# A change to a kernel

A Trainium2 kernel in Tile for eight cores. Each change is traced through the code before it is run; then its result is given, and at the end why.

## The inputs

From the reference program:

~~~python
kernel_name = 'mk_xattn_ffn_d1_seqx_r8_da9ce2'
~~~

The reference program's inputs, by name, type and shape, before any split over the cores:

~~~text
x: bfloat16 [16, 64, 128]
ctx_1024: bfloat16 [16, 64, 128]
L0_xattn_igate_kernel: bfloat16 [384, 8]
L0_xattn_igate_bias: bfloat16 [8]
L0_xattn_fgate_kernel: bfloat16 [384, 8]
L0_xattn_fgate_bias: bfloat16 [8]
L0_xattn_outnorm_weight: bfloat16 [8, 16]
L0_ffn_g1: bfloat16 [128]
L0_ffn_be1: bfloat16 [128]
L0_ffn_mix_w: bfloat16 [128, 128]
L0_ffn_mix_b: bfloat16 [128]
L0_ffn_g2: bfloat16 [128]
L0_ffn_be2: bfloat16 [128]
L0_ffn_router_w: bfloat16 [128, 8]
L0_ffn_w1: bfloat16 [8, 128, 512]
L0_ffn_b1: bfloat16 [8, 512]
L0_ffn_w2: bfloat16 [8, 512, 128]
L0_ffn_b2: bfloat16 [8, 128]
~~~

## The kernel

This version passes the check below.

~~~python
import numpy as np
from concourse import mybir
F32 = mybir.dt.float32
F16 = mybir.dt.float16
BF = mybir.dt.bfloat16
A = mybir.AluOpType
ACT = mybir.ActivationFunctionType
ENG = mybir.EngineType
X = mybir.AxisListType.X
EPS = 1e-5
def input_shard_spec():
    c = ("core_a", "core_b", "hbm")
    return {"x": (c, None, None), "ctx_1024": (c, None, None)}
def _const32():
    return np.concatenate([np.eye(128) - 1.0 / 128, np.full((128, 1), 1.0 / 128)], 1).astype(np.float32)
def _const16():
    k = np.arange(128)
    same_b = k[:, None] // 64 == k[None] // 64
    lsel = -((k[:, None, None] % 64 == np.arange(8)[None, :, None]) & same_b[:, None, :]).astype(np.float16)
    return lsel.reshape(128, -1)
def kernel(tc, ins, outs):
    nc = tc.nc
    out = outs[0]
    ins = {k: a[tuple([slice(None)] * len(a.shape))] for k, a in ins.items()}
    v, s, g, t = nc.vector, nc.scalar, nc.gpsimd, nc.tensor
    NB, S, E = 2, 64, 128
    H, DH = 8, 16
    NE, FF = 8, 512
    P = "L0_ffn_"
    n32j = nc.inline_tensor(_const32(), name="pack32j")
    n16 = nc.inline_tensor(_const16(), name="pack16")
    B2 = [slice(0, 64), slice(64, 128)]
    with (
        tc.sbuf_pool(name="const", bufs=1) as cp,
        tc.sbuf_pool(name="work", bufs=1) as wp,
        tc.sbuf_pool(name="hbuf", bufs=1) as hp,
        tc.psum_pool(name="banks", bufs=1) as qp,
    ):
        def ct(name, shape, dt=F32):
            return cp.tile(shape, dt, name=name)
        def wt(name, shape, dt=F32):
            return wp.tile(shape, dt, name=name)
        psum = qp.tile([128, 8, 512], F32, name="psum")
        def ps(bank, shape):
            if len(shape) == 2:
                return psum[:, bank, 0:shape[1]]
            return psum[:, bank, 0:shape[1] * shape[2]].rearrange("p (a b) -> p a b", a=shape[1])
        xs = wt("xs", [128, E], BF)
        cx = wt("cx", [128, E], BF)
        wg = ct("wg", [128, 2, 3, H], BF)
        bg = ct("bg", [128, 2, H], BF)
        tri_t = ct("tri", [128, 128])
        id_t = ct("id32", [128, 128])
        tri, id32 = tri_t[:], id_t[:]
        k16 = ct("k16", [128, 1024], F16)
        lsel = k16[:].rearrange("p (h t) -> p h t", h=H)
        jm_t = ct("jm", [128, E + 1])
        jm = jm_t[:]
        epsA = ct("epsA", [128, 1])
        msk = ct("msk", [128, S], BF)
        onw = ct("onw", [128, H, DH], BF)
        mixw = ct("mixw", [128, E], BF)
        cols = ct("cols", [128, 3], BF)
        be2c = ct("be2c", [128, 1], BF)
        w1 = ct("w1", [128, NE, FF], BF)
        w2 = ct("w2", [128, NE, 4, E], BF)
        b1r = ct("b1r", [128, FF], BF)
        kmb = ct("kmb", [128, H], BF)
        b1z = ct("b1z", [128, FF], BF)
        rw = ct("rw", [128, NE], BF)
        b2r = ct("b2r", [128, E], BF)
        idb = ct("idb", [128, 128], BF)
        jnk = ct("jnk", [128, 8])
        rwh = ct("rwh", [128, NE], BF)
        neg = ct("neg", [128, S])
        cmh = ct("cmh", [128, 128], F16)
        mh = ct("mh", [128, 1])
        vb = wt("vb", [128, NB, H, 34], BF)
        jb = ct("jb", [128, 128], BF)
        idh = ct("idh", [128, 128], F16)
        fi = wt("fi", [128, 2, 64])
        sp = wt("sp", [128, 64])
        sq = wt("sq", [128, H, DH + 1])
        x3x = wt("x3x", [128, E + 1])
        x3c = x3x[:, 0:E]
        g2r = ct("g2r", [128, E], BF)
        dbe = ct("dbe", [128, 128], BF)
        one = ct("one", [128, 128], BF)
        with tc.manual_schedule(engines={ENG.PE, ENG.Activation, ENG.DVE, ENG.Pool, ENG.SP}):
            v.memset(b1z[:], 0.0)
            v.memset(idb[:], 0.0)
            v.memset(b1r[:], 0.0)
            nc.sync.dma_start(out=xs[:], in_=ins["x"].rearrange("b s e -> (b s) e"))
            s.dma_start(out=cx[:], in_=ins["ctx_1024"].rearrange("b s e -> (b s) e"))
            nc.sync.dma_start(out=wg[:, 0], in_=ins["L0_xattn_fgate_kernel"].rearrange("(c p) h -> p c h", p=128))
            nc.sync.dma_start(out=wg[:, 1], in_=ins["L0_xattn_igate_kernel"].rearrange("(c p) h -> p c h", p=128))
            nc.sync.dma_start(out=bg[:, 0], in_=ins["L0_xattn_fgate_bias"].partition_broadcast(128))
            nc.sync.dma_start(out=k16[:], in_=n16[:, :])
            nc.sync.dma_start(out=bg[:, 1], in_=ins["L0_xattn_igate_bias"].partition_broadcast(128))
            nc.sync.dma_start(out=onw[:], in_=ins["L0_xattn_outnorm_weight"].partition_broadcast(128))
            nc.sync.dma_start(out=jm, in_=n32j[:, :])
            nc.sync.dma_start(out=mixw[:], in_=ins[P + "mix_w"])
            for j, k in enumerate(["g1", "be1", "mix_b"]):
                nc.sync.dma_start(out=cols[:, j:j + 1], in_=ins[P + k].unsqueeze(1))
            nc.sync.dma_start(out=be2c[:], in_=ins[P + "be2"].unsqueeze(1))
            nc.sync.dma_start(out=g2r[:], in_=ins[P + "g2"].partition_broadcast(128))
            nc.sync.dma_start(out=b1r[0:NE], in_=ins[P + "b1"])
            nc.sync.dma_start(out=rw[:], in_=ins[P + "router_w"])
            sts = {nm: wt(nm + "_st", [128, n]) for nm, n in (("x0", 9), ("x2", 15))}
            for st, n in zip(sts.values(), (6, 12)):
                v.memset(st[:, n:n + 2], 0.0)
                v.memset(st[:, n + 2:n + 3], E * EPS)
            v.memset(sq[:, :, DH:DH + 1], 1e-12)
            wz = b1z[:]
            def warm(tile, n, w=128):
                for _ in range(n):
                    t.matmul(tile[:, 0:w], lhsT=wz[:, 0:128], rhs=wz[:, 0:w], start=True, stop=True, skip_group_check=True)
            wp0 = ps(4, [128, 512])
            warm(wp0, 4, 512)
            g.affine_select(out=idb[:], in_=idb[:], compare_op=A.not_equal, fill=1.0, base=0,
                            pattern=[[-1, 128]], channel_multiplier=1)
            v.memset(kmb[:], 0.25)
            v.memset(id32, 0.0)
            v.memset(tri, 1.0)
            v.memset(msk[:], 0.0)
            g.affine_select(out=kmb[:], in_=kmb[:], compare_op=A.is_ge, fill=0.0, base=0,
                            pattern=[[-DH, H]], channel_multiplier=1)
            g.affine_select(out=kmb[:], in_=kmb[:], compare_op=A.is_ge, fill=0.0, base=DH - 1,
                            pattern=[[DH, H]], channel_multiplier=-1)
            for b in range(NB):
                g.affine_select(out=msk[B2[b]], in_=msk[B2[b]], compare_op=A.is_ge, fill=-30000.0, base=0,
                                pattern=[[1, S]], channel_multiplier=-1)
            g.affine_select(out=tri, in_=tri, compare_op=A.is_ge, fill=0.0, base=0,
                            pattern=[[1, 128]], channel_multiplier=-1)
            g.affine_select(out=id32, in_=id32, compare_op=A.not_equal, fill=1.0, base=0,
                            pattern=[[-1, 128]], channel_multiplier=1)
            v.memset(jnk[:], 1.0)
            s.activation(out=jnk[:, 0:1], in_=jnk[:, 7:8], func=ACT.Softplus)
            v.memset(mh[:], -0.5)
            v.memset(epsA[:], EPS * EPS / (1.0 + EPS))
            v.memset(vb[:], 0.0)
            v.memset(fi[:], 0.0)
            v.memset(sp[:], 0.0)
            v.memset(neg[:], -3.0e38)
            for b in range(NB):
                v.memset(vb[B2[b], b, :, 32:33], 1.0)
                v.memset(vb[B2[b], b, :, 33:34], -1.0)
            v.memset(b2r[:], 0.0)
            nc.sync.dma_start(out=b2r[0:NE], in_=ins[P + "b2"])
            for q_ in range(2):
                es = slice(4 * q_, 4 * q_ + 4)
                nc.sync.dma_start(out=w1[:, es], in_=ins[P + "w1"][es].rearrange("e d f -> d e f"))
                nc.sync.dma_start(out=w2[:, es], in_=ins[P + "w2"][es].rearrange("e (p c) d -> p e c d", c=4))
            v.tensor_scalar(out=jb[:], in0=idb[:], scalar1=-1.0 / 128, scalar2=None, op0=A.add)
            def stats(src, nm):
                mv = wt(nm + "_mv", [128, 2])
                st = sts[nm]
                v.bn_stats(out=st[:, 0:6], in_=src)
                v.bn_aggr(out=mv[:], in_=st[:])
                return mv
            px = ps(0, [128, 128])
            t.matmul(px, lhsT=xs[:], rhs=idb[:], start=True, stop=True)
            xT = wt("xT", [128, 128], BF)
            s.copy(xT[:], px[:])
            mv0 = stats(xs[:], "x0")
            v.memset(tri_t[0:64, 64:128], 0.0)
            rs0 = wt("rs0", [128, 1])
            g.tensor_tensor(out=rs0[:], in0=mv0[:, 1:2], in1=mh[:], op=A.pow)
            warm(wp0, 3)
            warm(wp0, 1, 64)
            pk = ps(1, [128, 128])
            t.matmul(pk, lhsT=cx[:], rhs=idb[:], start=True, stop=True)
            kT = wt("kT", [128, 128], BF)
            s.copy(kT[:], pk[:])
            c3 = cx[:].rearrange("p (h d) -> p h d", h=H)
            vs = wt("vs", [128, H])
            cg = [wt("cg0", [128, H]), wt("cg1", [128, H])]
            wc = ct("wc", [128, 2, H], F16)
            q = wt("q", [128, E], F16)
            def values(b):
                v.scalar_tensor_tensor(out=vb[B2[b], b, :, 0:16], scalar=-1.0 / DH, op0=A.mult, op1=A.add,
                                       in0=vs[B2[b]].unsqueeze(2).to_broadcast([64, H, DH]), in1=c3[B2[b]])
            NA = 4
            halves = ((0, NA), (NA, H - NA))
            pas = [ps(5, [128, NA, S]), ps(6, [128, H - NA, S])]
            def mask(k):
                t.matmul(pas[k][:], lhsT=idb[:], rhs=msk[:].unsqueeze(1).to_broadcast([128, halves[k][1], S]), start=True,
                         stop=False, skip_group_check=True)
            pws = [ps(2, [128, H]), ps(3, [128, H])]
            pgx = [ps(2, [128, H]), ps(3, [128, H])]
            def gate_w(k):
                t.matmul(pws[k][:], lhsT=jb[:], rhs=wg[:, k, 0], start=True, stop=True)
                v.tensor_copy(wc[:, k], pws[k][:])
            pcg = [ps(7, [128, H]), ps(1, [128, H])]
            def gate_c(k):
                t.matmul(pcg[k], lhsT=kT[:], rhs=wg[:, k, 1], start=True, stop=False)
                t.matmul(pcg[k], lhsT=kT[:], rhs=wg[:, k, 2], start=False, stop=True)
            def gate(k):
                v.scalar_tensor_tensor(out=fi[:, k, 0:H], in0=pgx[k][:], scalar=rs0[:], in1=cg[k][:], op0=A.mult, op1=A.add)
            v.tensor_reduce(out=vs[:], in_=c3, axis=X, op=A.add)
            gate_w(0)
            warm(wp0, 2)
            warm(wp0, 1, 64)
            gate_w(1)
            t.matmul(pgx[0][:], lhsT=xT[:], rhs=wc[:, 0], start=True, stop=True)
            gate_c(0)
            gate_c(1)
            s.copy(cg[1][:], pcg[1])
            v.scalar_tensor_tensor(out=cg[0][:], in0=pgx[0], scalar=rs0[:], in1=bg[:, 0], op0=A.mult, op1=A.add)
            values(0)
            v.tensor_tensor(out=fi[:, 0, 0:H], in0=pcg[0], in1=cg[0][:], op=A.add)
            s.activation(out=sp[:, 0:H], in_=fi[:, 0, 0:H], func=ACT.Softplus, scale=-1.0)
            s.preload_act_table_set("natural_log_exp_and_others")
            warm(wp0, 2)
            t.matmul(pgx[1][:], lhsT=xT[:], rhs=wc[:, 1], start=True, stop=True)
            gate(1)
            mask(0)
            mask(1)
            warm(wp0, 2, 64)
            v.tensor_scalar(out=q[:], in0=xs[:], scalar1=mv0[:, 0:1], scalar2=rs0[:], op0=A.subtract, op1=A.mult)
            values(1)
            v.tensor_copy(idh[:].rearrange("p (k a b) -> p k a b", k=2, a=16), idb[:].rearrange("p (a k b) -> p k a b", k=2, a=16))
            psc = [ps(7, [128, NA, S]), ps(1, [128, H - NA, S])]
            pga = ps(0, [128, S])
            for b in range(NB):
                t.matmul(pga[B2[b]], lhsT=fi[:, 1], rhs=id32[:, B2[b]], start=True, stop=False)
            for b in range(NB):
                t.matmul(pga[B2[b]], lhsT=sp[:], rhs=tri[:, B2[b]], start=False, stop=True)
            m1 = wt("m1", [128, S], BF)
            v.tensor_tensor_scan(out=m1[:], data0=pga[:], data1=neg[:], initial=-3.0e38, op0=A.max, op1=A.max)
            pat = ps(2, [128, H])
            t.matmul(pat[:], lhsT=tri, rhs=sp[:, 0:H], start=True, stop=True)
            pq = ps(1, [128, 128])
            t.matmul(pq[:], lhsT=q[:], rhs=idb[:], start=True, stop=True)
            qT = wt("qT", [128, 128], F16)
            at = wt("at", [128, H])
            v.tensor_tensor(out=at[:], in0=pat[:], in1=fi[:, 1, 0:H], op=A.add)
            v.tensor_copy(qT[:], pq[:])
            ahl = wt("ahl", [128, 2, H - NA], BF)
            v.tensor_copy(ahl[:, 0], at[:, NA:H])
            ncs = wt("ncs", [128, H])
            v.tensor_tensor(out=ncs[:], in0=pat[:], in1=bg[:, 1], op=A.subtract)
            v.tensor_tensor(out=ahl[:, 1], in0=at[:, NA:H], in1=ahl[:, 0], op=A.subtract)
            g1s = ct("g1s", [128, 1])
            v.tensor_scalar(out=g1s[:], in0=cols[:, 0:1], scalar1=float((1.0 + EPS) ** -0.5), scalar2=None, op0=A.mult)
            for pa, (h0, n) in zip(pas, halves):
                for h in range(n):
                    t.matmul(pa[:, h], lhsT=lsel[:, h0 + h], rhs=m1[:], start=False, stop=True, skip_group_check=True)
            pn = ps(3, [128, H])
            for b in range(NB):
                t.matmul(pn[B2[b]], lhsT=m1[:], rhs=lsel[:, :, 64 * b], start=True, stop=True, skip_group_check=True)
            ncm = wt("ncm", [128, H])
            v.tensor_tensor(out=ncm[:], in0=pn[:], in1=ncs[:], op=A.add)
            kblk = wt("kblk", [128, H, 128], BF)
            g.tensor_tensor(out=kblk[:], in0=kT[:].unsqueeze(1).to_broadcast([128, H, 128]),
                            in1=kmb[:].unsqueeze(2).to_broadcast([128, H, 128]), op=A.mult)
            for b in range(NB):
                g.tensor_tensor(out=vb[B2[b], b, :, 16:32], in0=vb[B2[b], b, :, 0:16], in1=onw[B2[b]], op=A.mult)
            def scores(k):
                h0, n = halves[k]
                for h in range(n):
                    for b in range(NB):
                        t.matmul(psc[k][B2[b], h], lhsT=kblk[:, h0 + h, B2[b]], rhs=qT[:, B2[b]], start=True, stop=True,
                                 skip_group_check=True)
            scores(0)
            for k in range(2):
                t.matmul(pas[1][:], lhsT=idb[:], rhs=ahl[:, k].unsqueeze(2).to_broadcast([128, H - NA, S]),
                         start=False, stop=True, skip_group_check=True)
            scores(1)
            ex = wt("ex", [128, H, S])
            cT = wt("cT", [128, H, S], F16)
            en = psum[:, 3:5, 0:76].rearrange("p k (h c) -> p k h c", c=DH + 3)[:, :, :, DH + 2]
            for h in range(NA):
                s.activation(out=ex[:, h], in_=pas[0][:, h], func=ACT.Exp, bias=at[:, h:h + 1])
            s.activation(out=ex[:, NA:H], in_=pas[1][:], func=ACT.Exp)
            s.activation(out=en, in_=ncm[:].rearrange("p (k h) -> p k h", k=2), func=ACT.Exp)
            t1 = ct("t1", [128, E])
            g.tensor_tensor(out=t1[:], in0=id32, in1=mixw[:], op=A.add)
            jg = ct("jg", [128, E + 1])
            def weigh(k, h0, h1):
                v.tensor_tensor(out=cT[:, h0:h1], in0=psc[k][:, h0 - 4 * k:h1 - 4 * k], in1=ex[:, h0:h1], op=A.mult)
            v.tensor_copy(jg[:, E:E + 1], cols[:, 1:2])
            v.tensor_scalar(out=jg[:, 0:E], in0=jm[:, 0:E], scalar1=g1s[:], scalar2=None, op0=A.mult)
            weigh(0, 0, 2)
            weigh(0, 2, NA)
            weigh(1, NA, H)
            groups = ((0, 4), (4, 8))
            phA = [ps(2, [128, 4, DH]), ps(6, [128, 4, DH])]
            phB = [ps(3, [128, 4, DH + 3]), ps(4, [128, 4, DH + 3])]
            pA1 = ps(0, [128, E + 1])
            px2 = ps(2, [128, 128])
            ssq, den, nx, n2, ldh, rh = (wt(nm, [128, H]) for nm in ("ssq", "den", "nx", "n2", "ldh", "rh"))
            a1t = ct("a1t", [128, E])
            rc = ct("rc", [128, 1])
            ya = wt("ya", [128, H, DH], F16)
            x2 = wt("x2", [128, E], F16)
            def values_out(k, h0, h1):
                for dst, c0, c1 in ((phA[k], 0, DH), (phB[k], DH, 2 * DH + 2)):
                    for h in range(h0, h1):
                        for b in range(NB):
                            t.matmul(dst[B2[b], h % 4, 0:c1 - c0], lhsT=cT[:, h], rhs=vb[:, b, h, c0:c1], start=True, stop=True,
                                     skip_group_check=True)
            def square(k):
                hs = slice(*groups[k])
                s.activation(out=sq[:, hs, 0:DH], in_=phA[k], func=ACT.Square, scale=250.0)
            def norm(k):
                hs = slice(*groups[k])
                v.tensor_reduce(out=nx[:, hs], in_=phB[k][:, :, DH:DH + 3], axis=X, op=A.max)
            def sum_sq(k):
                hs = slice(*groups[k])
                v.tensor_reduce(out=ssq[:, hs], in_=sq[:, hs], axis=X, op=A.add)
            def norm_sq(k):
                hs = slice(*groups[k])
                v.scalar_tensor_tensor(out=n2[:, hs], in0=nx[:, hs], scalar=2e-6, in1=nx[:, hs], op0=A.add, op1=A.mult)
            def total(k):
                hs = slice(*groups[k])
                v.tensor_tensor(out=den[:, hs], in0=n2[:, hs], in1=ssq[:, hs], op=A.add)
            def log(k):
                hs = slice(*groups[k])
                s.activation(out=ldh[:, hs], in_=den[:, hs], func=ACT.Ln, scale=1e-6)
            def root(k):
                hs = slice(*groups[k])
                s.activation(out=rh[:, hs], in_=ldh[:, hs], func=ACT.Exp, scale=-0.5)
            def heads_out(k):
                hs = slice(*groups[k])
                v.tensor_tensor(out=ya[:, hs], in0=phB[k][:, :, 0:DH], in1=rh[:, hs].unsqueeze(2).to_broadcast([128, 4, DH]), op=A.mult)
            def residual(k):
                hs, es = slice(*groups[k]), slice(64 * k, 64 * k + 64)
                v.tensor_tensor(out=x2[:, es], in0=ya[:, hs].rearrange("p h d -> p (h d)"), in1=xs[:, es], op=A.add)
            def moments(k):
                v.bn_stats(out=sts["x2"][:, 6 * k:6 * k + 6], in_=x2[:, 64 * k:64 * k + 64])
            t.matmul(pA1[:], lhsT=t1[:], rhs=jg[:], start=True, stop=True)
            s.copy(a1t[:], pA1[:, 0:E])
            values_out(0, 0, 2)
            values_out(0, 2, 4)
            values_out(1, 4, 8)
            v.tensor_tensor(out=rc[:], in0=pA1[:, E:E + 1], in1=cols[:, 2:3], op=A.add)
            square(0)
            square(1)
            norm(0)
            sum_sq(0)
            norm_sq(0)
            norm(1)
            total(0)
            sum_sq(1)
            norm_sq(1)
            total(1)
            pgj = [ps(1, [128, E + 1]), ps(0, [128, E + 1])]
            t.matmul(pgj[0], lhsT=a1t[:], rhs=jm, start=True, stop=True)
            t.matmul(pgj[1], lhsT=rc[:].to_broadcast([128, 128]), rhs=jm, start=True, stop=True)
            gj = ct("gj", [128, E + 1], F16)
            crow = ct("crow", [128, E + 1])
            log(0)
            s.copy(gj[:], pgj[0])
            root(0)
            log(1)
            root(1)
            s.copy(crow[:], pgj[1])
            t.matmul(px2[:], lhsT=xs[:], rhs=idb[:], start=True, stop=False)
            g.tensor_scalar(out=rwh[:], in0=rw[:], scalar1=0.5, scalar2=None, op0=A.mult)
            g.tensor_tensor(out=dbe[:], in0=idb[:], in1=be2c[:].to_broadcast([128, 128]), op=A.mult)
            p1s = {}
            PB = (5, 6, 7, 0, 1, 2, 3, 4)
            def pbank(e, bank):
                p1s[e] = ps(bank, [128, 512])
            pbank(0, 5)
            v.memset(x3x[:, E:E + 1], (E * EPS) ** 0.5)
            heads_out(0)
            v.memset(one[:], 1.0)
            residual(0)
            heads_out(1)
            moments(0)
            residual(1)
            v.memset(cmh[:], 0.0)
            moments(1)
            warm(p1s[0], 2, 512)
            def bias1(e, cs=(0, 1, 2, 3)):
                for c in cs:
                    t.matmul(p1s[e][:, 128 * c:128 * c + 128], lhsT=b1r[:, c::4], rhs=idb[:, e:e + 1].to_broadcast([128, 128]),
                             start=(c == cs[0]), stop=False, skip_group_check=True)
            t.matmul(px2[:], lhsT=ya[:].rearrange("p h d -> p (h d)"), rhs=idb[:], start=False, stop=True)
            warm(p1s[0], 4)
            x2T = wt("x2T", [128, 128], F16)
            s.copy(x2T[:], px2[:])
            mv2 = wt("x2_mv", [128, 2])
            v.bn_aggr(out=mv2[:], in_=sts["x2"][:])
            vr2 = wt("vr2", [128, 2])
            v.bn_aggr(out=vr2[:], in_=sts["x2"][:, 0:12])
            pp = ps(3, [128, E + 1])
            t.matmul(pp[:], lhsT=x2T[:], rhs=gj[:], start=True, stop=True)
            for e in range(5):
                if e:
                    pbank(e, PB[e])
                bias1(e)
            pbank(5, PB[5])
            pbank(6, PB[6])
            pbank(7, PB[7])
            bias1(7, (2, 3))
            ldz = wt("ldz", [128, 1])
            s.activation(out=ldz[:], in_=mv2[:, 1:2], func=ACT.Ln)
            rsz = wt("rsz", [128, 1])
            s.activation(out=rsz[:], in_=ldz[:], func=ACT.Exp, scale=-0.5)
            ld2 = wt("ld2", [128, 1])
            s.activation(out=ld2[:], in_=vr2[:, 1:2], func=ACT.Ln, bias=epsA[:])
            rs2 = wt("rs2", [128, 1])
            s.activation(out=rs2[:], in_=ld2[:], func=ACT.Exp, scale=-0.5)
            x2c = wt("x2c", [128, E], F16)
            v.tensor_scalar(out=x2c[:], in0=x2[:], scalar1=mv2[:, 0:1], scalar2=None, op0=A.subtract)
            zc = wt("zc", [128, E])
            v.scalar_tensor_tensor(out=zc[:], in0=x2c[:], scalar=rsz[:], in1=crow[:, 0:E], op0=A.mult, op1=A.add)
            v.scalar_tensor_tensor(out=x3c[:, 0:E], in0=pp[:, 0:E], scalar=rs2[:], in1=zc[:], op0=A.mult, op1=A.add)
            xsq = wt("xsq", [128, E + 1])
            ss3 = wt("ss3", [128, 1])
            v.scalar_tensor_tensor(out=xsq[:], in0=x3x[:], scalar=1.0, in1=x3x[:], op0=A.mult, op1=A.mult, accum_out=ss3[:])
            ld3 = wt("ld3", [128, 1])
            s.activation(out=ld3[:], in_=ss3[:], func=ACT.Ln, scale=1.0 / E)
            rs3 = wt("rs3", [128, 1])
            s.activation(out=rs3[:], in_=ld3[:], func=ACT.Exp, scale=-0.5)
            s.preload_act_table_set("silu_and_others")
            mn3 = wt("mn3", [128, 1])
            v.tensor_scalar(out=mn3[:], in0=pp[:, E:E + 1], scalar1=rs2[:], scalar2=crow[:, E:E + 1], op0=A.mult, op1=A.add)
            x3h = wt("x3h", [128, E], F16)
            v.tensor_tensor(out=x3h[:], in0=x3c[:], in1=g2r[:], op=A.mult)
            dg3 = wt("dg3", [128, 128], F16)
            v.tensor_scalar(out=dg3[:], in0=idh[:], scalar1=rs3[:], scalar2=None, op0=A.mult)
            acc0 = wt("acc0", [128, E], F16)
            v.scalar_tensor_tensor(out=acc0[:], in0=x3c[:], scalar=mn3[:], in1=x2[:], op0=A.add, op1=A.add)
            bias1(5)
            bias1(6)
            pn3 = p1s[7][:, 0:128]
            t.matmul(pn3, lhsT=dbe[:], rhs=one[:], start=False, stop=False, skip_group_check=True)
            t.matmul(pn3, lhsT=x3h[:], rhs=dg3[:], start=False, stop=True, skip_group_check=True)
            n3T = wt("n3T", [128, 128], F16)
            v.tensor_copy(n3T[:], pn3)
            hes, p2s = {}, {}
            def up(e, cs=(0, 1, 2, 3)):
                for c in cs:
                    t.matmul(p1s[e][:, 128 * c:128 * c + 128], lhsT=w1[:, e, c::4], rhs=n3T[:], start=False, stop=True,
                             skip_group_check=True)
            def hidden(*es):
                he = hp.tile([128, len(es), 512], BF, name=f"he{es[0]}")
                s.activation(out=he[:], in_=psum[:, PB[es[0]]:PB[es[0]] + len(es)], func=ACT.Silu)
                for k, e in enumerate(es):
                    hes[e] = he[:, k]
            def hidden_split(e, cs=(slice(0, 256), slice(256, 512))):
                if e not in hes:
                    hes[e] = hp.tile([128, 512], BF, name=f"he{e}")[:]
                for c in cs:
                    s.activation(out=hes[e][:, c], in_=p1s[e][:, c], func=ACT.Silu)
            def down(e, cs=(0, 1, 2, 3)):
                p2 = p2s[e] = ps(PB[0] if e == 7 else PB[e], [128, E])
                for c in cs:
                    t.matmul(p2[:], lhsT=hes[e][:, 128 * c:128 * c + 128], rhs=w2[:, e, c], start=(c == cs[0]), stop=(c == cs[-1]))
            def add(e, acc, o=None):
                o = hp.tile([128, E], F32, name=f"acc{e}") if o is None else o
                v.scalar_tensor_tensor(out=o[:], in0=p2s[e][:], scalar=cmb[:, e:e + 1], in1=acc[:], op0=A.mult, op1=A.add)
                return o
            pl = p1s[7][:, 128:128 + NE]
            t.matmul(pl[:], lhsT=n3T[:], rhs=rwh[:], start=False, stop=True, skip_group_check=True)
            up(0)
            mx = wt("mx", [128, 8])
            v.max(out=mx[:], in_=pl[:])
            th = wt("th", [128, NE])
            s.activation(out=th[:], in_=pl[:], func=ACT.Tanh, scale=-1.0, bias=mx[:, 0:1])
            hidden(0)
            up(1)
            up(2)
            hidden(1, 2)
            dn = wt("dn", [128, NE])
            v.tensor_scalar(out=dn[:], in0=th[:], scalar1=1.0, scalar2=None, op0=A.add)
            rdn = wt("rdn", [128, NE])
            v.reciprocal(rdn[:], dn[:])
            pe = wt("pe", [128, NE])
            sm = wt("sm", [128, 1])
            v.scalar_tensor_tensor(out=pe[:], in0=th[:], scalar=1.0, in1=rdn[:], op0=A.subtract, op1=A.mult, accum_out=sm[:])
            cb = wt("cb", [128, NE])
            v.scalar_tensor_tensor(out=cb[:], in0=pl[:], scalar=mx[:, 1:2], in1=pe[:], op0=A.is_ge, op1=A.mult)
            rsm = wt("rsm", [128, 1])
            v.reciprocal(rsm[:], sm[:])
            cmb = wt("cmb", [128, NE])
            v.tensor_scalar(out=cmb[:], in0=cb[:], scalar1=rsm[:], scalar2=None, op0=A.mult)
            v.tensor_scalar(out=cmh[:, 0:NE], in0=cb[:], scalar1=rsm[:], scalar2=None, op0=A.mult)
            cbT = wt("cbT", [128, 128], F16)
            up(3)
            up(4)
            hidden(3, 4)
            down(0)
            accA = wt("accA", [128, E])
            v.tensor_scalar(out=accA[:], in0=p2s[0][:], scalar1=cmb[:, 0:1], scalar2=None, op0=A.mult)
            up(5)
            hidden(5)
            up(7, (2, 3))
            up(6)
            pcb = p1s[7][:, 0:128]
            t.matmul(pcb, lhsT=cmh[:], rhs=idb[:], start=True, stop=True, skip_group_check=True)
            v.tensor_copy(cbT[:], pcb)
            down(1)
            accA = add(1, accA)
            down(2)
            accB = hp.tile([128, E], F32, name="accB")
            v.tensor_scalar(out=accB[:], in0=p2s[2][:], scalar1=cmb[:, 2:3], scalar2=None, op0=A.mult)
            hidden(6)
            psb = psum[:, PB[0], 128:256]
            t.matmul(psb, lhsT=idh[:], rhs=acc0[:], start=True, stop=False, skip_group_check=True)
            t.matmul(psb, lhsT=cbT[:], rhs=b2r[:], start=False, stop=True, skip_group_check=True)
            bias1(7, (0, 1))
            up(7, (0, 1))
            nb = wt("nb", [128, E])
            v.tensor_tensor(out=nb[:], in0=psb, in1=accA[:], op=A.add)
            hidden_split(7, (slice(128, 512), slice(0, 128)))
            down(3)
            accA = add(3, nb)
            down(4)
            accB = add(4, accB)
            down(5)
            accA = add(5, accA)
            down(6)
            accB = add(6, accB, wt("accBh", [128, E], F16))
            down(7, (1, 2, 3, 0))
            accA = add(7, accA, wt("accAh", [128, E], F16))
            mine = wt("mine", [128, E], BF)
            v.tensor_tensor(out=mine[:], in0=accA[:], in1=accB[:], op=A.add)
        every = wt("every", [128, 2, 4, E], BF)
        with tc.collective(replica_groups=[list(range(8))], shared_outs=[every[:]], sems=2) as cc:
            for k in range(2):
                cc.remote_dma_broadcast_einops(every[:, k], mine[B2[k]], remote_sem=cc.sems[k],
                                               repeat="R (a b) f -> S (R a) b f", sizes={"a": 16, "b": 4})
            for k in range(2):
                cc.wait_inc(cc.sems[k], 16, acquire=[every[:, k]])
        rows = out.rearrange("b s e -> (b s) e").rearrange("(p k b) e -> k p b e", k=2, b=4)
        for k in range(2):
            nc.sync.dma_start(out=rows[k], in_=every[:, k])
~~~

## The check

Each version is built for the chip and then run in the instruction-level simulator with its race detector on. The run must end, and the outputs must be finite and agree with the reference within bounds. A version can fail by a data race, a semaphore race, a deadlock, NaN or inf, wrong values, a read of memory that it has not written, or a refusal by the build. The simulator fills memory that was never written with NaN and refuses most reads of bytes that still belong to an earlier tile. Tile gives a tile its slot at its first write; tiles of one tag take their slots in the order in which the code first writes them, while other ready work may be reordered; a deadlock over slots is found when the kernel is built.

## Change 1, to the kernel above

~~~diff
--- before.py
+++ after.py
@@ -56,7 +56,6 @@
         lsel = k16[:].rearrange("p (h t) -> p h t", h=H)
         jm_t = ct("jm", [128, E + 1])
         jm = jm_t[:]
-        epsA = ct("epsA", [128, 1])
         msk = ct("msk", [128, S], BF)
         onw = ct("onw", [128, H, DH], BF)
         mixw = ct("mixw", [128, E], BF)
@@ -106,10 +105,10 @@
             nc.sync.dma_start(out=g2r[:], in_=ins[P + "g2"].partition_broadcast(128))
             nc.sync.dma_start(out=b1r[0:NE], in_=ins[P + "b1"])
             nc.sync.dma_start(out=rw[:], in_=ins[P + "router_w"])
-            sts = {nm: wt(nm + "_st", [128, n]) for nm, n in (("x0", 9), ("x2", 15))}
-            for st, n in zip(sts.values(), (6, 12)):
+            st0, st2 = wt("st0", [128, 9]), wt("st2", [128, 24])
+            for st, n, val in ((st0, 6, EPS), (st2, 6, EPS * EPS / (1.0 + EPS)), (st2, 15, EPS)):
                 v.memset(st[:, n:n + 2], 0.0)
-                v.memset(st[:, n + 2:n + 3], E * EPS)
+                v.memset(st[:, n + 2:n + 3], E * val)
             v.memset(sq[:, :, DH:DH + 1], 1e-12)
             wz = b1z[:]
             def warm(tile, n, w=128):
@@ -137,7 +136,6 @@
             v.memset(jnk[:], 1.0)
             s.activation(out=jnk[:, 0:1], in_=jnk[:, 7:8], func=ACT.Softplus)
             v.memset(mh[:], -0.5)
-            v.memset(epsA[:], EPS * EPS / (1.0 + EPS))
             v.memset(vb[:], 0.0)
             v.memset(fi[:], 0.0)
             v.memset(sp[:], 0.0)
@@ -152,17 +150,13 @@
                 nc.sync.dma_start(out=w1[:, es], in_=ins[P + "w1"][es].rearrange("e d f -> d e f"))
                 nc.sync.dma_start(out=w2[:, es], in_=ins[P + "w2"][es].rearrange("e (p c) d -> p e c d", c=4))
             v.tensor_scalar(out=jb[:], in0=idb[:], scalar1=-1.0 / 128, scalar2=None, op0=A.add)
-            def stats(src, nm):
-                mv = wt(nm + "_mv", [128, 2])
-                st = sts[nm]
-                v.bn_stats(out=st[:, 0:6], in_=src)
-                v.bn_aggr(out=mv[:], in_=st[:])
-                return mv
             px = ps(0, [128, 128])
             t.matmul(px, lhsT=xs[:], rhs=idb[:], start=True, stop=True)
             xT = wt("xT", [128, 128], BF)
             s.copy(xT[:], px[:])
-            mv0 = stats(xs[:], "x0")
+            mv0 = wt("mv0", [128, 2])
+            v.bn_stats(out=st0[:, 0:6], in_=xs[:])
+            v.bn_aggr(out=mv0[:], in_=st0[:])
             v.memset(tri_t[0:64, 64:128], 0.0)
             rs0 = wt("rs0", [128, 1])
             g.tensor_tensor(out=rs0[:], in0=mv0[:, 1:2], in1=mh[:], op=A.pow)
@@ -251,11 +245,14 @@
                 t.matmul(pn[B2[b]], lhsT=m1[:], rhs=lsel[:, :, 64 * b], start=True, stop=True, skip_group_check=True)
             ncm = wt("ncm", [128, H])
             v.tensor_tensor(out=ncm[:], in0=pn[:], in1=ncs[:], op=A.add)
+            t1 = ct("t1", [128, E])
             kblk = wt("kblk", [128, H, 128], BF)
             g.tensor_tensor(out=kblk[:], in0=kT[:].unsqueeze(1).to_broadcast([128, H, 128]),
                             in1=kmb[:].unsqueeze(2).to_broadcast([128, H, 128]), op=A.mult)
             for b in range(NB):
                 g.tensor_tensor(out=vb[B2[b], b, :, 16:32], in0=vb[B2[b], b, :, 0:16], in1=onw[B2[b]], op=A.mult)
+                if b == 0:
+                    g.tensor_tensor(out=t1[:], in0=id32, in1=mixw[:], op=A.add)
             def scores(k):
                 h0, n = halves[k]
                 for h in range(n):
@@ -274,8 +271,6 @@
                 s.activation(out=ex[:, h], in_=pas[0][:, h], func=ACT.Exp, bias=at[:, h:h + 1])
             s.activation(out=ex[:, NA:H], in_=pas[1][:], func=ACT.Exp)
             s.activation(out=en, in_=ncm[:].rearrange("p (k h) -> p k h", k=2), func=ACT.Exp)
-            t1 = ct("t1", [128, E])
-            g.tensor_tensor(out=t1[:], in0=id32, in1=mixw[:], op=A.add)
             jg = ct("jg", [128, E + 1])
             def weigh(k, h0, h1):
                 v.tensor_tensor(out=cT[:, h0:h1], in0=psc[k][:, h0 - 4 * k:h1 - 4 * k], in1=ex[:, h0:h1], op=A.mult)
@@ -327,14 +322,13 @@
             def residual(k):
                 hs, es = slice(*groups[k]), slice(64 * k, 64 * k + 64)
                 v.tensor_tensor(out=x2[:, es], in0=ya[:, hs].rearrange("p h d -> p (h d)"), in1=xs[:, es], op=A.add)
-            def moments(k):
-                v.bn_stats(out=sts["x2"][:, 6 * k:6 * k + 6], in_=x2[:, 64 * k:64 * k + 64])
+            def moments(k, at):
+                v.bn_stats(out=st2[:, at:at + 6], in_=x2[:, 64 * k:64 * k + 64])
             t.matmul(pA1[:], lhsT=t1[:], rhs=jg[:], start=True, stop=True)
             s.copy(a1t[:], pA1[:, 0:E])
             values_out(0, 0, 2)
             values_out(0, 2, 4)
             values_out(1, 4, 8)
-            v.tensor_tensor(out=rc[:], in0=pA1[:, E:E + 1], in1=cols[:, 2:3], op=A.add)
             square(0)
             square(1)
             norm(0)
@@ -342,6 +336,7 @@
             norm_sq(0)
             norm(1)
             total(0)
+            v.tensor_tensor(out=rc[:], in0=pA1[:, E:E + 1], in1=cols[:, 2:3], op=A.add)
             sum_sq(1)
             norm_sq(1)
             total(1)
@@ -369,10 +364,10 @@
             v.memset(one[:], 1.0)
             residual(0)
             heads_out(1)
-            moments(0)
+            moments(0, 0)
             residual(1)
-            v.memset(cmh[:], 0.0)
-            moments(1)
+            moments(0, 18)
+            moments(1, 9)
             warm(p1s[0], 2, 512)
             def bias1(e, cs=(0, 1, 2, 3)):
                 for c in cs:
@@ -383,9 +378,9 @@
             x2T = wt("x2T", [128, 128], F16)
             s.copy(x2T[:], px2[:])
             mv2 = wt("x2_mv", [128, 2])
-            v.bn_aggr(out=mv2[:], in_=sts["x2"][:])
+            v.bn_aggr(out=mv2[:], in_=st2[:, 9:24])
             vr2 = wt("vr2", [128, 2])
-            v.bn_aggr(out=vr2[:], in_=sts["x2"][:, 0:12])
+            v.bn_aggr(out=vr2[:], in_=st2[:, 0:15])
             pp = ps(3, [128, E + 1])
             t.matmul(pp[:], lhsT=x2T[:], rhs=gj[:], start=True, stop=True)
             for e in range(5):
@@ -398,12 +393,13 @@
             bias1(7, (2, 3))
             ldz = wt("ldz", [128, 1])
             s.activation(out=ldz[:], in_=mv2[:, 1:2], func=ACT.Ln)
+            ld2 = wt("ld2", [128, 1])
+            s.activation(out=ld2[:], in_=vr2[:, 1:2], func=ACT.Ln)
             rsz = wt("rsz", [128, 1])
             s.activation(out=rsz[:], in_=ldz[:], func=ACT.Exp, scale=-0.5)
-            ld2 = wt("ld2", [128, 1])
-            s.activation(out=ld2[:], in_=vr2[:, 1:2], func=ACT.Ln, bias=epsA[:])
             rs2 = wt("rs2", [128, 1])
             s.activation(out=rs2[:], in_=ld2[:], func=ACT.Exp, scale=-0.5)
+            v.memset(cmh[:], 0.0)
             x2c = wt("x2c", [128, E], F16)
             v.tensor_scalar(out=x2c[:], in0=x2[:], scalar1=mv2[:, 0:1], scalar2=None, op0=A.subtract)
             zc = wt("zc", [128, E])
~~~

### Trace

1. The hunks in order.
- `epsA` tile and its memset are removed.
- `sts` gives way to `st0` [128, 9] and `st2` [128, 24]. The memset loop now has three trips over (tile, n, val).
- `stats()` is removed. `mv0` is allocated by name, with `bn_stats` into `st0[:, 0:6]` and `bn_aggr` over all of `st0`.
- The `t1` tile moves up to before `kblk`, and its Pool add into the `b == 0` trip of the `vb` loop.
- `moments(k)` becomes `moments(k, at)`, writing `st2[:, at:at+6]`.
- The `rc` add (reads PSUM bank 0) moves from before `square(0)` to after `total(0)`.
- The calls become `moments(0, 0)`, `moments(0, 18)`, `moments(1, 9)`. The `cmh` memset moves to after `rs2`.
- `mv2` aggregates `st2[:, 9:24]` and `vr2` aggregates `st2[:, 0:15]`.
- The `ld2` Ln loses its bias and goes before the `rsz` Exp.

2. The constant triples. The old code used columns n:n+2 = 0 and n+2 = `E * EPS`: a group of count 0, mean 0 and sum of squares 128e-5, so the aggregate variance gains EPS. The new trips are:
- Trip 1: `st0`, n = 6. Columns 6, 7 are 0 and column 8 is 128·EPS, the same bytes as before within width 9.
- Trip 2: `st2`, n = 6. Columns 6, 7 are 0 and column 8 is 128·EPS²/(1+EPS), about 1.28e-8.
- Trip 3: `st2`, n = 15. Columns 15, 16 are 0 and column 17 is 128·EPS.
Every write lies inside width 24.

3. Is every column of `st2` written before its read? `moments(0, 0)` fills 0..5, the constants fill 6..8, `moments(1, 9)` fills 9..14, the constants fill 15..17, and `moments(0, 18)` fills 18..23. That covers 0..23 with no overlap, so neither a constant triple is overwritten nor a NaN column left. All of these are DVE instructions issued before `v.bn_aggr(out=mv2[:], in_=st2[:, 9:24])`.

4. Are the aggregates the same numbers?
- `mv2` reads 9:24, which is 15 columns or five triples: half 1 (two triples), the EPS constant, half 0 (two triples). Counts are 32+32+0+32+32 = 128. The mean is that of all 128 columns and the variance is var + EPS, as before.
- `vr2` reads 0:15: half 0, the small constant, half 1. Its count is 128 and its variance is var + EPS²/(1+EPS), exactly what `bias=epsA[:]` added inside the Ln.
The zero-count triple now sits in the middle rather than at the end. Could that divide by zero? In a pairwise merge the running count before it is already 64, so the divisor is 64 and the mean is kept; in a plain sum, order is immaterial. The Trainium skill does not give the merge formula. Both forms give finite and equal results up to rounding.

5. The split at 1.28e-8: can rounding lose it? Yes, it may be absorbed against a sum of squares of order 128. The lost term is about 1e-10 against the variance of `x2`, which is a residual sum with float32 inputs. The effect is far below the fp16 and bf16 rounding around it. The old bias add would lose it too for a variance near 1.

6. Names. `sts` was read by the memset loop, `stats`, `moments` and the two aggregates; the diff replaces all five. `epsA` had one reader, the `ld2` Ln, now without bias. `mv0` is still read by the `rs0` pow and the `q` scale, after its `bn_aggr`. The parameter `at` hides the tile `at` only inside `moments`, whose body does not need that tile. The loop variable `n` is rebound before later uses (`for pa, (h0, n) in zip(pas, halves)`). `st0`, `st2` and `mv0` are new tile names that clash with none printed, so each has its own slot in a bufs=1 pool and no release is awaited.

7. The x2 statistics around the residuals. DVE order is now `residual(0)`, `heads_out(1)`, `moments(0, 0)`, `residual(1)`, `moments(0, 18)`, `moments(1, 9)`. `moments(0, 18)` rereads `x2[:, 0:64]`, written by `residual(0)` three instructions earlier. `moments(1, 9)` reads 64:128, written by `residual(1)`. The Trainium skill's vector engine page warns that the pipeline flush does not make a same-engine read after write safe; in its measurements a semaphore or an intervening DVE op removes the stale read. Here Tile draws the dependence from the tile accesses and emits the waits, and none is hand-written. The removed `cmh` memset also leaves `moments(0, 18)` between writer and reader. The `bn_aggr` directly behind `moments(1, 9)` rests on the same tracked dependence.

8. The moved `rc`. It reads `pA1[:, E:E + 1]`, bank 0, column 128. Who writes bank 0 next? The `values_out` matmuls target banks 2, 6, 3 and 4. `pgj[0]` is bank 1. `pgj[1]` is bank 0, and its matmul takes `lhsT=rc[:].to_broadcast(...)`, issued after `total(1)`, so it must wait for `rc`. The ACT copy `a1t` also reads bank 0, and two engines reading one bank can collide. Both read bank 0 of the same tile, so the bank tracker serialises them, with `s.copy(a1t...)` traced first. `rc` has one PSUM input and one SBUF input, which is legal. No cycle forms: nothing among `square(0)` to `total(0)` needs `rc`.

9. The moved `t1`. Its Pool inputs are `id32` (memset on DVE, then `affine_select` on Pool) and `mixw` (an SP load), both issued far earlier. Both are in SBUF, as Pool requires. Pool order is now `kblk`, `vb` half 0, `t1`, `vb` half 1. The writes of `t1` touch its own tile. Its reader, the `pA1` matmul on PE, comes later and waits. Could Pool stall a producer that `t1` needs? `mixw` waits on no Pool work, so no loop exists. `vb` half 1 is delayed slightly, but the `values_out` matmuls wait on it.

10. The moved `cmh` memset. Its first later write is `v.tensor_scalar(out=cmh[:, 0:NE]...)` and its reader is the `pcb` matmul. The memset stands before `x2c` on DVE, ahead of both, so columns 8..127 are zero when read and columns 0..7 keep the gates.

11. ACT order: Ln, Ln, Exp, Exp. `ldz` and `rsz` pair up, as do `ld2` and `rs2`, and each Exp reads its own Ln. All run under `natural_log_exp_and_others`. `vr2` is written on DVE before `ld2` reads it. The Ln input is a positive variance, so no NaN arises. Putting `ld2` before `rsz` makes ACT wait for `vr2`, whose `bn_aggr` is on DVE and depends on nothing from `rsz`, so this cannot deadlock.

12. The tiles' columns grow by nine fp32 less one removed, 32 bytes per partition before padding. Operand starts at column 9 (36 bytes) and column 18 (72 bytes) are multiples of 4.

13. Weighing. No fault was found. The riskiest new access is the read of `st2[:, 9:24]` with halves out of order and a zero-count triple in the middle. It is closed by the writes `moments(1, 9)`, `moments(0, 18)` and the memset trip (`st2`, 15, EPS), which fill it exactly with counts summing to 128. Next is the later `rc` read of bank 0, closed by the `pgj[1]` matmul taking `rc` as its operand. The forecast is that the version will pass.

Verdict before the run: it passes the check (chance of passing: 95 in 100).

### Result

The version passed the check.

## Why change 1 passed

A near version produced NaN or inf:

~~~text
concourse.bass_interp.WorkerFailure: Worker process crashed during simulation: 1 (exit code 1), 2 (exit code 1), 3 (exit code 1), 4 (exit code 1), 5 (exit code 1), 6 (exit code 1), 7 (exit code 1), 8 (exit code 1)
Worker 1 raised bass_rust.NonfiniteError: vr2_423 has 128 nan elements, 100%
(The other workers' errors are in this exception's `raised`, and on stderr.)
~~~

From that version to this one:

~~~diff
--- before.py
+++ after.py
@@ -106,6 +106,6 @@
             nc.sync.dma_start(out=b1r[0:NE], in_=ins[P + "b1"])
             nc.sync.dma_start(out=rw[:], in_=ins[P + "router_w"])
-            st0, st2 = wt("st0", [128, 9]), wt("st2", [128, 18])
-            for st, n, val in ((st0, 6, EPS), (st2, 0, EPS * EPS / (1.0 + EPS)), (st2, 15, EPS)):
+            st0, st2 = wt("st0", [128, 9]), wt("st2", [128, 24])
+            for st, n, val in ((st0, 6, EPS), (st2, 6, EPS * EPS / (1.0 + EPS)), (st2, 15, EPS)):
                 v.memset(st[:, n:n + 2], 0.0)
                 v.memset(st[:, n + 2:n + 3], E * val)
@@ -323,6 +323,6 @@
                 hs, es = slice(*groups[k]), slice(64 * k, 64 * k + 64)
                 v.tensor_tensor(out=x2[:, es], in0=ya[:, hs].rearrange("p h d -> p (h d)"), in1=xs[:, es], op=A.add)
-            def moments(k):
-                v.bn_stats(out=st2[:, 6 * k + 3:6 * k + 9], in_=x2[:, 64 * k:64 * k + 64])
+            def moments(k, at):
+                v.bn_stats(out=st2[:, at:at + 6], in_=x2[:, 64 * k:64 * k + 64])
             t.matmul(pA1[:], lhsT=t1[:], rhs=jg[:], start=True, stop=True)
             s.copy(a1t[:], pA1[:, 0:E])
@@ -365,8 +365,8 @@
             residual(0)
             heads_out(1)
-            moments(0)
+            moments(0, 0)
             residual(1)
-            v.memset(cmh[:], 0.0)
-            moments(1)
+            moments(0, 18)
+            moments(1, 9)
             warm(p1s[0], 2, 512)
             def bias1(e, cs=(0, 1, 2, 3)):
@@ -379,5 +379,5 @@
             s.copy(x2T[:], px2[:])
             mv2 = wt("x2_mv", [128, 2])
-            v.bn_aggr(out=mv2[:], in_=st2[:, 3:18])
+            v.bn_aggr(out=mv2[:], in_=st2[:, 9:24])
             vr2 = wt("vr2", [128, 2])
             v.bn_aggr(out=vr2[:], in_=st2[:, 0:15])
@@ -400,4 +400,5 @@
             rs2 = wt("rs2", [128, 1])
             s.activation(out=rs2[:], in_=ld2[:], func=ACT.Exp, scale=-0.5)
+            v.memset(cmh[:], 0.0)
             x2c = wt("x2c", [128, E], F16)
             v.tensor_scalar(out=x2c[:], in0=x2[:], scalar1=mv2[:, 0:1], scalar2=None, op0=A.subtract)
~~~

The risky place is the zero-count triple inside the range that `bn_aggr` merges. The third column of such a triple carries a constant and its count is 0. In the near version `st2` is 18 wide. Trip (`st2`, 0, ...) puts that triple in columns 0..2, and `moments` writes columns 3..8 and 9..14. `v.bn_aggr(out=vr2[:], in_=st2[:, 0:15])` then begins with a count of 0. A merge that divides by the count so far likely computes 0/0, which fits "vr2_423 has 128 nan elements, 100%": `vr2` holds 256 elements, and 128 is the size of one of its columns, such as the `vr2[:, 1:2]` that the `ld2` Ln reads.

Its `mv2` reads `st2[:, 3:18]`, which starts with a half of 64 elements. The message does not name it.

The passing version has (`st2`, 6, ...), `moments(0, 0)`, `moments(1, 9)` and `moments(0, 18)`. So `0:15` is half 0, constant, half 1, and `9:24` is half 1, constant, half 0. Each range has counted 64 elements before its constant, and each totals 128. The two orders need half 0 stored twice, hence width 24.

The deciding rule, that no range may open with a zero-count triple, comes from the message together with the differing lines. The chip's result for a leading one is not run.

The trace in hindsight. The forecast was right. Step 4 decided it: it asked whether the zero-count triple could divide by zero and closed that with the 64 elements already counted. Step 7 is false where it says `x2[:, 0:64]` was "written by `residual(0)` three instructions earlier". `heads_out(1)`, `moments(0, 0)` and `residual(1)` stand between, so the write is four instructions earlier. Step 5 is false where it calls `x2` a residual sum "with float32 inputs": `residual` adds `ya`, an F16 tile, and `xs`, a BF tile, and writes the F16 tile `x2`. Step 4's merge rested on a guess between two formulas; the near run favours one that divides by the running count. The result settles the moved `rc`, `t1` and `cmh` for the simulator only.

To carry over. When a hand-made zero-count triple is placed in a `bn_aggr` input, check for each aggregated range that a triple with nonzero count comes before it, and that every column of the range is written.
